# Pool engine start-up ordering between the `half_ones` fills and the row-index additions

A Trainium2 kernel in raw Bass, reviewed for correctness before it was run.

## The reference

~~~python
import numpy as np
import jax
import jax.numpy as jnp
def _softmax(x, axis=-1):
    return jax.nn.softmax(x, axis=axis)
def _gelu(x):
    return jax.nn.gelu(x, approximate=True)
def _silu(x):
    return jax.nn.silu(x)
def _sigmoid(x):
    return jax.nn.sigmoid(x)
def _layernorm(x, axis=-1, eps=1e-05):
    m = jnp.mean(x, axis=axis, keepdims=True)
    v = jnp.var(x, axis=axis, keepdims=True)
    return (x - m) / jnp.sqrt(v + eps)
def _scatter_add(tgt, idx, src, axis=0):
    return tgt.at[idx].add(src)
def _segment_sum(src, seg, n):
    return jax.ops.segment_sum(src, seg, n)
kernel_name = 'mk_dlrm_tower_d1_rec_r8_9929d6'
def setup_inputs(seed: int=0):
    np.random.seed(seed)
    _w = jnp.asarray
    def _rec_inputs():
        import jax
        import jax.numpy as jnp
        _tk = jax.random.key(seed)
        dense_ctx = jax.random.normal(jax.random.fold_in(_tk, 190), (1024, 16), jnp.float32)
        ids = jnp.stack([jax.random.randint(jax.random.fold_in(_tk, 200 + f), (1024,), 0, v, jnp.int32) for f, v in enumerate([12500, 1250, 125000, 12500, 12500, 12500, 1000, 125000, 125000, 12500, 1000, 1000, 1000, 1000, 1000, 1250, 125000, 1250, 1000, 125000, 125000, 125000, 1000, 1250, 1250, 12500, 1250, 1250, 1000, 1000, 1000, 1250])], axis=1)
        tbl_0 = 0.05 * jax.random.normal(jax.random.fold_in(_tk, 500 + 0), (12500, 32), jnp.float32)
        tbl_1 = 0.05 * jax.random.normal(jax.random.fold_in(_tk, 500 + 1), (1250, 32), jnp.float32)
        tbl_2 = 0.05 * jax.random.normal(jax.random.fold_in(_tk, 500 + 2), (125000, 32), jnp.float32)
        tbl_3 = 0.05 * jax.random.normal(jax.random.fold_in(_tk, 500 + 3), (12500, 32), jnp.float32)
        tbl_4 = 0.05 * jax.random.normal(jax.random.fold_in(_tk, 500 + 4), (12500, 32), jnp.float32)
        tbl_5 = 0.05 * jax.random.normal(jax.random.fold_in(_tk, 500 + 5), (12500, 32), jnp.float32)
        tbl_6 = 0.05 * jax.random.normal(jax.random.fold_in(_tk, 500 + 6), (1000, 32), jnp.float32)
        tbl_7 = 0.05 * jax.random.normal(jax.random.fold_in(_tk, 500 + 7), (125000, 32), jnp.float32)
        tbl_8 = 0.05 * jax.random.normal(jax.random.fold_in(_tk, 500 + 8), (125000, 32), jnp.float32)
        tbl_9 = 0.05 * jax.random.normal(jax.random.fold_in(_tk, 500 + 9), (12500, 32), jnp.float32)
        tbl_10 = 0.05 * jax.random.normal(jax.random.fold_in(_tk, 500 + 10), (1000, 32), jnp.float32)
        tbl_11 = 0.05 * jax.random.normal(jax.random.fold_in(_tk, 500 + 11), (1000, 32), jnp.float32)
        tbl_12 = 0.05 * jax.random.normal(jax.random.fold_in(_tk, 500 + 12), (1000, 32), jnp.float32)
        tbl_13 = 0.05 * jax.random.normal(jax.random.fold_in(_tk, 500 + 13), (1000, 32), jnp.float32)
        tbl_14 = 0.05 * jax.random.normal(jax.random.fold_in(_tk, 500 + 14), (1000, 32), jnp.float32)
        tbl_15 = 0.05 * jax.random.normal(jax.random.fold_in(_tk, 500 + 15), (1250, 32), jnp.float32)
        tbl_16 = 0.05 * jax.random.normal(jax.random.fold_in(_tk, 500 + 16), (125000, 32), jnp.float32)
        tbl_17 = 0.05 * jax.random.normal(jax.random.fold_in(_tk, 500 + 17), (1250, 32), jnp.float32)
        tbl_18 = 0.05 * jax.random.normal(jax.random.fold_in(_tk, 500 + 18), (1000, 32), jnp.float32)
        tbl_19 = 0.05 * jax.random.normal(jax.random.fold_in(_tk, 500 + 19), (125000, 32), jnp.float32)
        tbl_20 = 0.05 * jax.random.normal(jax.random.fold_in(_tk, 500 + 20), (125000, 32), jnp.float32)
        tbl_21 = 0.05 * jax.random.normal(jax.random.fold_in(_tk, 500 + 21), (125000, 32), jnp.float32)
        tbl_22 = 0.05 * jax.random.normal(jax.random.fold_in(_tk, 500 + 22), (1000, 32), jnp.float32)
        tbl_23 = 0.05 * jax.random.normal(jax.random.fold_in(_tk, 500 + 23), (1250, 32), jnp.float32)
        tbl_24 = 0.05 * jax.random.normal(jax.random.fold_in(_tk, 500 + 24), (1250, 32), jnp.float32)
        tbl_25 = 0.05 * jax.random.normal(jax.random.fold_in(_tk, 500 + 25), (12500, 32), jnp.float32)
        tbl_26 = 0.05 * jax.random.normal(jax.random.fold_in(_tk, 500 + 26), (1250, 32), jnp.float32)
        tbl_27 = 0.05 * jax.random.normal(jax.random.fold_in(_tk, 500 + 27), (1250, 32), jnp.float32)
        tbl_28 = 0.05 * jax.random.normal(jax.random.fold_in(_tk, 500 + 28), (1000, 32), jnp.float32)
        tbl_29 = 0.05 * jax.random.normal(jax.random.fold_in(_tk, 500 + 29), (1000, 32), jnp.float32)
        tbl_30 = 0.05 * jax.random.normal(jax.random.fold_in(_tk, 500 + 30), (1000, 32), jnp.float32)
        tbl_31 = 0.05 * jax.random.normal(jax.random.fold_in(_tk, 500 + 31), (1250, 32), jnp.float32)
        _rk = jax.random.fold_in(_tk, 7)
        W_top1 = 0.0830455 * jax.random.normal(jax.random.fold_in(_tk, 801), (145, 512), jnp.float32)
        W_top2 = 0.0441942 * jax.random.normal(jax.random.fold_in(_tk, 802), (512, 256), jnp.float32)
        W_top3 = 0.0625 * jax.random.normal(jax.random.fold_in(_tk, 803), (256, 1), jnp.float32)
        b_top1 = jnp.zeros((512,), jnp.float32)
        b_top2 = jnp.zeros((256,), jnp.float32)
        return (dense_ctx, ids, tbl_0, tbl_1, tbl_2, tbl_3, tbl_4, tbl_5, tbl_6, tbl_7, tbl_8, tbl_9, tbl_10, tbl_11, tbl_12, tbl_13, tbl_14, tbl_15, tbl_16, tbl_17, tbl_18, tbl_19, tbl_20, tbl_21, tbl_22, tbl_23, tbl_24, tbl_25, tbl_26, tbl_27, tbl_28, tbl_29, tbl_30, tbl_31, W_top1, b_top1, W_top2, b_top2, W_top3)
    dense_ctx, ids, tbl_0, tbl_1, tbl_2, tbl_3, tbl_4, tbl_5, tbl_6, tbl_7, tbl_8, tbl_9, tbl_10, tbl_11, tbl_12, tbl_13, tbl_14, tbl_15, tbl_16, tbl_17, tbl_18, tbl_19, tbl_20, tbl_21, tbl_22, tbl_23, tbl_24, tbl_25, tbl_26, tbl_27, tbl_28, tbl_29, tbl_30, tbl_31, W_top1, b_top1, W_top2, b_top2, W_top3 = _rec_inputs()
    def _L0_rec_setup():
        import jax, jax.numpy as jnp
        import numpy as np
        def _cin(x, Ws, bs):
            B, F, D = x.shape
            h = x
            directs = []
            n_layers = len(Ws)
            for i, (W, b) in enumerate(zip(Ws, bs)):
                O = W.shape[0]
                H = h.shape[1]
                z = jnp.einsum('bhd,bmd,ohm->bod', h, x, W.reshape(O, H, F))
                z = jax.nn.relu(z + b[None, :, None])
                if i < n_layers - 1:
                    half = O // 2
                    h, direct = (z[:, :half, :], z[:, half:, :])
                else:
                    direct = z
                directs.append(direct)
            out = jnp.concatenate(directs, axis=1)
            return jnp.sum(out, axis=-1)
        key = jax.random.key(seed)
        ks = jax.random.split(key, 4)
        B, F, D = (256, 32, 32)
        x = jax.random.normal(ks[0], (B, F, D), dtype=jnp.float32)
        W0 = jax.random.normal(ks[1], (128, 32 * F), dtype=jnp.float32) * 0.05
        W1 = jax.random.normal(ks[2], (128, 64 * F), dtype=jnp.float32) * 0.05
        W2 = jax.random.normal(ks[3], (1, 64 * F), dtype=jnp.float32) * 0.05
        return {'x': x, 'W0': W0, 'b0': jnp.zeros((128,), jnp.float32), 'W1': W1, 'b1': jnp.zeros((128,), jnp.float32), 'W2': W2, 'b2': jnp.zeros((1,), jnp.float32)}
    _L0_rec_all = _L0_rec_setup()
    _L0_rec_in = {k: v for k, v in _L0_rec_all.items() if k in ('W0', 'b0', 'W1', 'b1', 'W2', 'b2')}
    del _L0_rec_all
    return {'dense_ctx': dense_ctx, 'ids': ids, 'tbl_0': tbl_0, 'tbl_1': tbl_1, 'tbl_2': tbl_2, 'tbl_3': tbl_3, 'tbl_4': tbl_4, 'tbl_5': tbl_5, 'tbl_6': tbl_6, 'tbl_7': tbl_7, 'tbl_8': tbl_8, 'tbl_9': tbl_9, 'tbl_10': tbl_10, 'tbl_11': tbl_11, 'tbl_12': tbl_12, 'tbl_13': tbl_13, 'tbl_14': tbl_14, 'tbl_15': tbl_15, 'tbl_16': tbl_16, 'tbl_17': tbl_17, 'tbl_18': tbl_18, 'tbl_19': tbl_19, 'tbl_20': tbl_20, 'tbl_21': tbl_21, 'tbl_22': tbl_22, 'tbl_23': tbl_23, 'tbl_24': tbl_24, 'tbl_25': tbl_25, 'tbl_26': tbl_26, 'tbl_27': tbl_27, 'tbl_28': tbl_28, 'tbl_29': tbl_29, 'tbl_30': tbl_30, 'tbl_31': tbl_31, 'W_top1': W_top1, 'b_top1': b_top1, 'W_top2': W_top2, 'b_top2': b_top2, 'W_top3': W_top3, 'L0_rec_W0': _L0_rec_in['W0'], 'L0_rec_b0': _L0_rec_in['b0'], 'L0_rec_W1': _L0_rec_in['W1'], 'L0_rec_b1': _L0_rec_in['b1'], 'L0_rec_W2': _L0_rec_in['W2'], 'L0_rec_b2': _L0_rec_in['b2']}
def reference(dense_ctx, ids, tbl_0, tbl_1, tbl_2, tbl_3, tbl_4, tbl_5, tbl_6, tbl_7, tbl_8, tbl_9, tbl_10, tbl_11, tbl_12, tbl_13, tbl_14, tbl_15, tbl_16, tbl_17, tbl_18, tbl_19, tbl_20, tbl_21, tbl_22, tbl_23, tbl_24, tbl_25, tbl_26, tbl_27, tbl_28, tbl_29, tbl_30, tbl_31, W_top1, b_top1, W_top2, b_top2, W_top3, L0_rec_W0, L0_rec_b0, L0_rec_W1, L0_rec_b1, L0_rec_W2, L0_rec_b2):
    import jax
    import jax.numpy as jnp
    def _L0_rec_ref(x, W0, b0, W1, b1, W2, b2):
        import jax, jax.numpy as jnp
        import numpy as np
        def _cin(x, Ws, bs):
            B, F, D = x.shape
            h = x
            directs = []
            n_layers = len(Ws)
            for i, (W, b) in enumerate(zip(Ws, bs)):
                O = W.shape[0]
                H = h.shape[1]
                z = jnp.einsum('bhd,bmd,ohm->bod', h, x, W.reshape(O, H, F))
                z = jax.nn.relu(z + b[None, :, None])
                if i < n_layers - 1:
                    half = O // 2
                    h, direct = (z[:, :half, :], z[:, half:, :])
                else:
                    direct = z
                directs.append(direct)
            out = jnp.concatenate(directs, axis=1)
            return jnp.sum(out, axis=-1)
        return _cin(x, (W0, W1, W2), (b0, b1, b2))
    e = jnp.stack([tbl_0[ids[:, 0]], tbl_1[ids[:, 1]], tbl_2[ids[:, 2]], tbl_3[ids[:, 3]], tbl_4[ids[:, 4]], tbl_5[ids[:, 5]], tbl_6[ids[:, 6]], tbl_7[ids[:, 7]], tbl_8[ids[:, 8]], tbl_9[ids[:, 9]], tbl_10[ids[:, 10]], tbl_11[ids[:, 11]], tbl_12[ids[:, 12]], tbl_13[ids[:, 13]], tbl_14[ids[:, 14]], tbl_15[ids[:, 15]], tbl_16[ids[:, 16]], tbl_17[ids[:, 17]], tbl_18[ids[:, 18]], tbl_19[ids[:, 19]], tbl_20[ids[:, 20]], tbl_21[ids[:, 21]], tbl_22[ids[:, 22]], tbl_23[ids[:, 23]], tbl_24[ids[:, 24]], tbl_25[ids[:, 25]], tbl_26[ids[:, 26]], tbl_27[ids[:, 27]], tbl_28[ids[:, 28]], tbl_29[ids[:, 29]], tbl_30[ids[:, 30]], tbl_31[ids[:, 31]]], axis=1)
    z = _L0_rec_ref(e, L0_rec_W0, L0_rec_b0, L0_rec_W1, L0_rec_b1, L0_rec_W2, L0_rec_b2)
    z = z.reshape(z.shape[0], -1)
    h = jnp.concatenate([z, dense_ctx], axis=1)
    h = jnp.maximum(h @ W_top1 + b_top1, 0.0)
    h = jnp.maximum(h @ W_top2 + b_top2, 0.0)
    y = h @ W_top3
    return y
_drawn_inputs = setup_inputs
def setup_inputs(seed=0):
    import zlib
    import numpy as np
    out = dict(_drawn_inputs(seed))
    spreads = {'b_top1': (0.0, 2.0),
     'b_top2': (0.0, 0.447),
     'L0_rec_b0': (0.0, 0.1),
     'L0_rec_b1': (0.0, 0.1)}
    factors = {'tbl_0': 8.0,
     'tbl_1': 8.0,
     'tbl_2': 8.0,
     'tbl_3': 8.0,
     'tbl_4': 8.0,
     'tbl_5': 8.0,
     'tbl_6': 8.0,
     'tbl_7': 8.0,
     'tbl_8': 8.0,
     'tbl_9': 8.0,
     'tbl_10': 8.0,
     'tbl_11': 8.0,
     'tbl_12': 8.0,
     'tbl_13': 8.0,
     'tbl_14': 8.0,
     'tbl_15': 8.0,
     'tbl_16': 8.0,
     'tbl_17': 8.0,
     'tbl_18': 8.0,
     'tbl_19': 8.0,
     'tbl_20': 8.0,
     'tbl_21': 8.0,
     'tbl_22': 8.0,
     'tbl_23': 8.0,
     'tbl_24': 8.0,
     'tbl_25': 8.0,
     'tbl_26': 8.0,
     'tbl_27': 8.0,
     'tbl_28': 8.0,
     'tbl_29': 8.0,
     'tbl_30': 8.0,
     'tbl_31': 8.0,
     'L0_rec_W0': 8.0,
     'L0_rec_W1': 3.63,
     'L0_rec_W2': 8.0,
     'dense_ctx': 3.712}
    for name, (base, spread) in spreads.items():
        noise = np.random.default_rng([zlib.crc32(name.encode()), seed]).standard_normal(out[name].shape)
        drawn = base * np.exp(spread * noise) if base else spread * noise
        out[name] = jnp.asarray(drawn.astype(out[name].dtype))
    for name, factor in factors.items():
        out[name] = (out[name] * factor).astype(out[name].dtype)
    return out
~~~

## The kernel before

This version failed with a data race:

~~~text
RaceCondition: Serialization hazard (Pool instruction with Q7 core 0 writing SBUF partitions 64-79 then Pool instruction with Q7 core 4 writing SBUF partitions 64-79): the earlier instruction is Pool instruction #9 and engine Pool is only synchronized with Pool instructions through #7 when the current instruction issues; two Q7 cores both reading, or both writing, the same 16 SBUF partitions at the same time can corrupt data and hang the Pool engine (seen on trn2 hardware). Make the Pool engine wait for the earlier instruction's completion before it issues the current one.
Earlier instruction:
I-57 :  PL Memset out=[dt.float32@half_ones_set+2049:[[32, 64], [1, 1]]] mode=Const constant=1065353216  update:S[ones_ready]++1
Current instruction:
I-59 :  PL TensorTensor wait:S[ids_loaded]>=32 out=[dt.int32@rows_sb_set:[[32, 128], [1, 32]]] in=[dt.int32@ids_sb_set:[[256, 128], [1, 32]], dt.int32@base_sb_set:[[32, 128], [1, 32]]] op=AluOpType.add  update:S[rows_made]++1
~~~

~~~python
from contextlib import ExitStack
import concourse.bass as bass
from concourse import mybir
F32 = mybir.dt.float32
I32 = mybir.dt.int32
ALU = mybir.AluOpType
ACT = mybir.ActivationFunctionType
AX_X = mybir.AxisListType.X
P = 128
BANK = 512
BATCH, FIELDS, DIM = 1024, 32, 32
HID = 64
CHUNK = 1024
ROWS = CHUNK // DIM
CHUNKS = BATCH * DIM // CHUNK
QUADS = P // FIELDS
PART = CHUNK // QUADS
GATHERS = PART // DIM
ROLLS = 4
H_ROLL = 16
UNROLL = 4
RING = 8
T0, T1 = ROLLS, ROLLS * ROLLS
DENSE = 16
TOP1, TOP2 = 512, 256
M1, M2 = TOP1 // P, TOP2 // P
def x_shift(quad, b):
    return ROLLS * quad + b
def first0(c):
    return (c - 1) * (T0 + T1) + T0 if not isinstance(c, int) or c > 0 else 0
def first1(c):
    last = isinstance(c, int) and c == CHUNKS - 1
    return c * (T0 + T1) + T0 + (0 if last else T0)
def build_tower(nc, gather_ids, row_base, table, w0, w0_swapped, w1, w2, b0, b1, b2,
                dense_t, wt1a, wt1b, bt1, wt2, bt2, wt3, out):
    with ExitStack() as ctx:
        def sb(name, shape, dt=F32):
            return ctx.enter_context(nc.sbuf_tensor(name, shape, dt))
        def psum(name, cols):
            return ctx.enter_context(nc.psum_tensor(name, [P, cols], F32))
        def sem(name):
            return ctx.enter_context(nc.semaphore(name))
        x_dram = nc.dram_tensor("x_dram", [CHUNKS, 2, FIELDS, CHUNK], F32).ap()
        w0_sb = sb("w0_sb", [P, T0 + QUADS, P])
        w0_swap = sb("w0_swap", [P, T0 + QUADS, P])
        w1_sb = sb("w1_sb", [P, T1, P])
        w2_sb = sb("w2_sb", [P, QUADS, HID])
        b0_sb = sb("b0_sb", [P, 1])
        b1_sb = sb("b1_sb", [P, 1])
        b2_sb = sb("b2_sb", [P, 1])
        half_ones = sb("half_ones", [P, FIELDS])
        wt1a_sb = sb("wt1a_sb", [P, TOP1])
        wt1b_sb = sb("wt1b_sb", [1 + DENSE, TOP1])
        wt2_sb = sb("wt2_sb", [P, M1, TOP2])
        wt3_sb = sb("wt3_sb", [P, M2])
        bt1_sb = sb("bt1_sb", [P, M1])
        bt2_sb = sb("bt2_sb", [P, M2])
        ids_sb = sb("ids_sb", [P, CHUNKS * GATHERS], I32)
        base_sb = sb("base_sb", [P, UNROLL * GATHERS], I32)
        rows_sb = sb("rows_sb", [P, UNROLL * GATHERS], I32)
        gathered = sb("gathered", [P, UNROLL, PART])
        x_part = sb("x_part", [P, 2, PART])
        x_part16 = sb("x_part16", [P, 2, PART])
        x_base = sb("x_base", [P, 2, CHUNK])
        x_roll = sb("x_roll", [P, 2, ROLLS, CHUNK])
        h_roll = sb("h_roll", [P, 2, ROLLS, CHUNK])
        pairs16 = sb("pairs16", [P, 2, PART])
        prod = sb("prod", [P, RING, CHUNK])
        direct = sb("direct", [P, 2, CHUNK])
        h2 = sb("h2", [P, 2, BANK])
        h2v = sb("h2v", [P, UNROLL, BANK])
        z2_sb = sb("z2_sb", [P, BANK])
        z2_sum = sb("z2_sum", [P, CHUNKS // UNROLL * (BANK // DIM)])
        top_a = sb("top_a", [P, BATCH])
        top_b = sb("top_b", [1 + DENSE, BATCH])
        mlp1 = h_roll[:, 0, :, :]
        mlp2 = x_roll[:, 0, 0:M2, :]
        y_sb = sb("y_sb", [1, BATCH])
        z0_ps = psum("z0_ps", CHUNK)
        z1_ps = psum("z1_ps", CHUNK)
        v_ps = psum("v_ps", BANK)
        z2_ps = psum("z2_ps", BANK)
        mlp_ps = psum("mlp_ps", 2 * BANK)
        ids_loaded = sem("ids_loaded")
        rows_made = sem("rows_made")
        gather_done = [sem(f"gather_done{u}") for u in range(UNROLL)]
        x_stored = [sem(f"x_stored{s}") for s in range(2)]
        x_base_loaded = [sem(f"x_base_loaded{s}") for s in range(2)]
        x_roll_loaded = [[sem(f"x_roll_loaded{s}_{b}") for b in range(ROLLS)] for s in range(2)]
        w0_loaded = sem("w0_loaded")
        w1_loaded = sem("w1_loaded")
        mlp_loaded = sem("mlp_loaded")
        w0_ready = sem("w0_ready")
        ones_zeroed = sem("ones_zeroed")
        ones_ready = sem("ones_ready")
        pairs16_ready = sem("pairs16_ready")
        prod_ready = sem("prod_ready")
        prod_used = sem("prod_used")
        z0_done = sem("z0_done")
        z1_done = sem("z1_done")
        v_done = sem("v_done")
        z2_done = sem("z2_done")
        h1_ready = sem("h1_ready")
        h1_rolled = [sem(f"h1_rolled{s}") for s in range(2)]
        direct0_ready = sem("direct0_ready")
        direct1_ready = sem("direct1_ready")
        h2_ready = sem("h2_ready")
        h2v_ready = sem("h2v_ready")
        direct_summed = sem("direct_summed")
        z2_relu = sem("z2_relu")
        z2_summed = sem("z2_summed")
        z2_row = sem("z2_row")
        mlp_done = sem("mlp_done")
        mlp_relu = sem("mlp_relu")
        y_ready = sem("y_ready")
        y_stored = sem("y_stored")
        def wait(eng, s, value):
            if not isinstance(value, int) or value > 0:
                eng.wait_ge(s, value)
        def settled(eng, value):
            return value if isinstance(value, int) else eng.snap(eng.to_reg(value))
        def over_chunks(eng, step, tail_chunks=0):
            for u in range(UNROLL):
                step(u, u)
            with eng.Fori(1, CHUNKS // UNROLL - 1) as group:
                for u in range(UNROLL):
                    step(group * UNROLL + u, u)
            for u in range(UNROLL):
                step(CHUNKS - UNROLL + u, u)
        def is_last(c):
            return isinstance(c, int) and c == CHUNKS - 1
        block = ctx.enter_context(nc.Block())
        @block.gpsimd
        def _(pool):
            pool.dma_start(ids_sb[:, :], gather_ids).then_inc(ids_loaded, 16)
            pool.dma_start(base_sb[:, :], row_base).then_inc(ids_loaded, 16)
            nc.gpsimd.memset(half_ones[:, :], 0.0).then_inc(ones_zeroed, 1)
            pool.wait_ge(ones_zeroed, 1)
            nc.gpsimd.memset(half_ones[0:HID, 0:1], 1.0).then_inc(ones_ready, 1)
            nc.gpsimd.memset(half_ones[HID:P, 1:2], 1.0).then_inc(ones_ready, 1)
            pool.wait_ge(ids_loaded, 32)
            def gather_group(group):
                cols = UNROLL * GATHERS
                made = settled(pool, group + 1)
                for u in range(UNROLL):
                    wait(pool, gather_done[u], 16 * GATHERS * group)
                    if not isinstance(group, int):
                        pool.wait_ge(x_stored[u % 2], 16 * (group * UNROLL + u - UNROLL - u % 2 + 2))
                nc.gpsimd.tensor_tensor(rows_sb[:, :], ids_sb[:, bass.ds(group * cols, cols)], base_sb[:, :],
                                        ALU.add).then_inc(rows_made, 1)
                pool.wait_ge(ids_loaded, 32)
                pool.wait_ge(rows_made, made)
                for u in range(UNROLL):
                    for g in range(GATHERS):
                        col = u * GATHERS + g
                        nc.gpsimd.indirect_dma_start(
                            gathered[:, u, g * DIM:(g + 1) * DIM], None, table,
                            bass.IndirectOffsetOnAxis(ap=rows_sb[:, col:col + 1], axis=0),
                        ).then_inc(gather_done[u], 16)
            gather_group(0)
            with pool.Fori(1, CHUNKS // UNROLL) as group:
                gather_group(group)
        @block.sync
        def _(sp):
            def store_x(c, u):
                at = c * (2 * FIELDS * CHUNK)
                sp.wait_ge(gather_done[u], 16 * GATHERS * ((c - u) // UNROLL + 1) if isinstance(c, int)
                           else (c - u) * (16 * GATHERS // UNROLL) + 16 * GATHERS)
                for copy in range(2):
                    to = bass.AP(x_dram.tensor, at + copy * (FIELDS * CHUNK),
                                 [[PART, QUADS], [CHUNK, FIELDS], [1, PART]])
                    sp.dma_start(to, gathered[:, u, :]).then_inc(x_stored[u % 2], 16)
            def load_x(c, u):
                s = u % 2
                at = c * (2 * FIELDS * CHUNK)
                reuses = not isinstance(c, int) or c > 1
                stored = settled(sp, 16 * (c - s + 2))
                if reuses:
                    before = settled(sp, c - 1)
                    products0_before = settled(sp, first0(c - 2) + T0)
                    products1_before = [settled(sp, first1(c - 2) + ROLLS * (b + 1)) for b in range(ROLLS)]
                sp.wait_ge(x_stored[s], stored)
                if reuses:
                    sp.wait_ge(v_done, before)
                    sp.wait_ge(pairs16_ready, before)
                    sp.wait_ge(prod_ready, products0_before)
                sp.dma_start(x_base[:, s, :], bass.AP(x_dram.tensor, at, [[0, QUADS], [CHUNK, FIELDS], [1, CHUNK]])
                             ).then_inc(x_base_loaded[s], 16)
                sp.dma_start(x_part[:, s, :], bass.AP(x_dram.tensor, at,
                                                      [[PART, QUADS], [CHUNK, FIELDS], [1, PART]])
                             ).then_inc(x_base_loaded[s], 16)
                sp.dma_start(x_part16[:, s, :], bass.AP(x_dram.tensor, at + FIELDS // 2 * CHUNK,
                                                        [[PART, QUADS], [CHUNK, FIELDS], [1, PART]])
                             ).then_inc(x_base_loaded[s], 16)
                for b in range(ROLLS):
                    if reuses:
                        sp.wait_ge(prod_ready, products1_before[b])
                    src = bass.AP(x_dram.tensor, at + x_shift(0, b) * CHUNK,
                                  [[x_shift(1, 0) * CHUNK, QUADS], [CHUNK, FIELDS], [1, CHUNK]])
                    sp.dma_start(x_roll[:, s, b, :], src).then_inc(x_roll_loaded[s][b], 16)
            store_x(0, 0)
            def step(c, u):
                if not is_last(c):
                    store_x(c + 1, (u + 1) % UNROLL)
                load_x(c, u)
            over_chunks(sp, step)
        @block.vector
        def _(dve):
            dve.wait_ge(w0_loaded, 32)
            nc.vector.tensor_tensor(w0_sb[:, :, :], w0_sb[:, :, :], w0_swap[:, :, :], ALU.add).then_inc(w0_ready, 1)
            def product(n, slot, in0, in1):
                wait(dve, prod_used, n - RING + 1)
                nc.vector.tensor_tensor(prod[:, slot, :], in0, in1, ALU.mult).then_inc(prod_ready, 1)
            def products0(c, u):
                s = u % 2
                slot = 0 if isinstance(c, int) and c == 0 else (first0(u) if u else first0(UNROLL)) % RING
                dve.wait_ge(x_base_loaded[s], (c - s + 2) * 24)
                wait(dve, z0_done, c - 1)
                nc.vector.tensor_tensor(pairs16[:, s, :], x_part[:, s, :], x_part16[:, s, :], ALU.mult
                                        ).then_inc(pairs16_ready, 1)
                for b in range(ROLLS):
                    dve.wait_ge(x_roll_loaded[s][b], (c - s + 2) * 8)
                    product(first0(c) + b, (slot + b) % RING, x_base[:, s, :], x_roll[:, s, b, :])
            def layer2(c, u):
                dve.wait_ge(v_done, c + 1)
                dve.wait_ge(h2_ready, 2 * (c + 1))
                if not isinstance(c, int) or c >= UNROLL:
                    dve.wait_ge(z2_done, z2_group(c, u))
                nc.vector.tensor_tensor(h2v[:, u, :], v_ps[:, :], h2[:, u % 2, :], ALU.mult).then_inc(h2v_ready, 1)
            def sum_direct(c, u):
                dve.wait_ge(direct0_ready, c + 1)
                dve.wait_ge(direct1_ready, c + 1)
                nc.vector.tensor_reduce(top_a[:, bass.ds(c * ROWS, ROWS)],
                                        direct[:, u % 2, :].rearrange("p (r d) -> p r d", d=DIM),
                                        AX_X, ALU.add).then_inc(direct_summed, 1)
            def z2_group(c, u):
                return (c - u) // UNROLL if isinstance(c, int) else group_of[0]
            def sum_z2(group):
                dve.wait_ge(z2_relu, group + 1)
                cols = BANK // DIM
                nc.vector.tensor_reduce(z2_sum[:, bass.ds(group * cols, cols)],
                                        z2_sb[:, :].rearrange("p (r d) -> p r d", d=DIM),
                                        AX_X, ALU.add).then_inc(z2_summed, 1)
            def products1(c, u):
                s = u % 2
                slot = (first1(u) + (T0 if is_last(c) else 0)) % RING
                if is_last(c):
                    slot = first1(c) % RING
                dve.wait_ge(h1_ready, 2 * (c + 1))
                dve.wait_ge(h1_rolled[s], (c - s + 2) * (16 * (ROLLS - 1)))
                for b in range(ROLLS):
                    for a in range(ROLLS):
                        i = b * ROLLS + a
                        product(first1(c) + i, (slot + i) % RING, h_roll[:, s, a, :], x_roll[:, s, b, :])
                        if i == 6 and (not isinstance(c, int) or c > 0):
                            layer2(c - 1, (u - 1) % UNROLL)
                            sum_direct(c - 1, (u - 1) % UNROLL)
                        if i == T1 - 1 and u == 1 and (not isinstance(c, int) or c > UNROLL):
                            sum_z2(z2_group(c, u) - 1)
            group_of = [None]
            def step(c, u):
                if not is_last(c):
                    products0(c + 1, (u + 1) % UNROLL)
                products1(c, u)
            products0(0, 0)
            for u in range(UNROLL):
                step(u, u)
            with dve.Fori(1, CHUNKS // UNROLL - 1) as group:
                for u in range(UNROLL):
                    group_of[0] = group - 1 if u == 0 else group
                    c = group * UNROLL + u
                    if u == 1:
                        step_group = group
                    step(c, u)
            for u in range(UNROLL):
                step(CHUNKS - UNROLL + u, u)
            layer2(CHUNKS - 1, UNROLL - 1)
            sum_direct(CHUNKS - 1, UNROLL - 1)
            sum_z2(CHUNKS // UNROLL - 1)
        @block.tensor
        def _(pe):
            def mm(*args, **kw):
                return nc.tensor.matmul(*args, **kw)
            def accumulate(ps, n, slot, weights, start, stop):
                pe.wait_ge(prod_ready, n + 1)
                for j in range(CHUNK // BANK):
                    cols = slice(j * BANK, (j + 1) * BANK)
                    last = mm(ps[:, cols], weights, prod[:, slot, cols], start=start, stop=stop)
                last.then_inc(prod_used, 1)
                return last
            def layer0(c, u):
                s = u % 2
                slot = 0 if isinstance(c, int) and c == 0 else (first0(u) if u else first0(UNROLL)) % RING
                wait(pe, h1_ready, 2 * c)
                wait(pe, direct0_ready, c)
                accumulate(z0_ps, first0(c), slot, w0_sb[:, 0, :], True, False)
                pe.wait_ge(pairs16_ready, c + 1)
                for q in range(QUADS):
                    mm(z0_ps[:, q * PART:(q + 1) * PART], w0_sb[:, T0 + q, :], pairs16[:, s, :],
                       start=False, stop=False)
                for b in range(1, ROLLS):
                    accumulate(z0_ps, first0(c) + b, (slot + b) % RING, w0_sb[:, b, :], False, b == ROLLS - 1)
                pe.drain().then_inc(z0_done, 1)
            def layer2_v(c, u):
                wait(pe, h2v_ready, c)
                for q in range(QUADS):
                    half, at = divmod(q * PART, BANK)
                    last = mm(v_ps[half * HID:(half + 1) * HID, at:at + PART], w2_sb[:, q, :],
                              x_part[:, u % 2, :], start=True, stop=True)
                last.then_inc(v_done, 1)
            def layer2_sum(h2v_count, z2_relu_count):
                pe.wait_ge(h2v_ready, h2v_count)
                wait(pe, z2_relu, z2_relu_count)
                for u in range(UNROLL):
                    last = mm(z2_ps[FIELDS * u:FIELDS * (u + 1), :], half_ones[:, :], h2v[:, u, :],
                              start=True, stop=True)
                last.then_inc(z2_done, 1)
            def layer1(c, u, group):
                slot = first1(c) % RING if is_last(c) else first1(u) % RING
                wait(pe, h2_ready, 2 * c)
                wait(pe, direct1_ready, c)
                for i in range(T1):
                    last = accumulate(z1_ps, first1(c) + i, (slot + i) % RING, w1_sb[:, i, :], i == 0, i == T1 - 1)
                    if i == 4:
                        layer2_v(c, u)
                    if i == 11 and u == 0 and (not isinstance(c, int) or c > 0):
                        layer2_sum(c, group - 1)
                pe.drain().then_inc(z1_done, 1)
            def step(c, u, group):
                if not is_last(c):
                    layer0(c + 1, (u + 1) % UNROLL)
                layer1(c, u, group)
            pe.wait_ge(w0_ready, 1)
            layer0(0, 0)
            pe.wait_ge(w1_loaded, 32)
            pe.wait_ge(ones_ready, 2)
            for u in range(UNROLL):
                step(u, u, 0)
            with pe.Fori(1, CHUNKS // UNROLL - 1) as group:
                for u in range(UNROLL):
                    step(group * UNROLL + u, u, group)
            for u in range(UNROLL):
                step(CHUNKS - UNROLL + u, u, CHUNKS // UNROLL - 1)
            layer2_sum(CHUNKS, CHUNKS // UNROLL - 1)
            pe.wait_ge(mlp_loaded, 16 * 7)
            pe.wait_ge(direct_summed, CHUNKS)
            pe.wait_ge(z2_row, 16 * 2 * UNROLL)
            n = 0
            halves = BATCH // BANK
            for j in range(halves):
                for m in range(M1):
                    wait(pe, mlp_relu, n - 1)
                    to = mlp_ps[:, n % 2 * BANK:(n % 2 + 1) * BANK]
                    cols = slice(j * BANK, (j + 1) * BANK)
                    mm(to, wt1a_sb[:, m * P:(m + 1) * P], top_a[:, cols], start=True, stop=False)
                    mm(to, wt1b_sb[:, m * P:(m + 1) * P], top_b[:, cols], start=False, stop=True
                       ).then_inc(mlp_done, 1)
                    n += 1
            for j in range(halves):
                pe.wait_ge(mlp_relu, (j + 1) * M1)
                for m in range(M2):
                    wait(pe, mlp_relu, n - 1)
                    for k in range(M1):
                        last = mm(mlp_ps[:, n % 2 * BANK:(n % 2 + 1) * BANK], wt2_sb[:, k, m * P:(m + 1) * P],
                                  mlp1[:, k, j * BANK:(j + 1) * BANK], start=k == 0, stop=k == M1 - 1)
                    last.then_inc(mlp_done, 1)
                    n += 1
            for j in range(halves):
                pe.wait_ge(mlp_relu, halves * M1 + (j + 1) * M2)
                wait(pe, mlp_relu, n - 1)
                for k in range(M2):
                    last = mm(mlp_ps[0:1, n % 2 * BANK:(n % 2 + 1) * BANK], wt3_sb[:, k:k + 1],
                              mlp2[:, k, j * BANK:(j + 1) * BANK], start=k == 0, stop=k == M2 - 1)
                last.then_inc(mlp_done, 1)
                n += 1
        @block.scalar
        def _(act):
            act.dma_start(w0_sb[:, :, :], w0).then_inc(w0_loaded, 16)
            act.dma_start(w0_swap[:, :, :], w0_swapped).then_inc(w0_loaded, 16)
            act.dma_start(b0_sb[:, :], b0).then_inc(mlp_loaded, 16)
            act.dma_start(b1_sb[:, :], b1).then_inc(mlp_loaded, 16)
            act.dma_start(b2_sb[:, :], b2).then_inc(mlp_loaded, 16)
            act.dma_start(w1_sb[:, :, :], w1).then_inc(w1_loaded, 16)
            act.dma_start(w2_sb[:, :, :], w2).then_inc(w1_loaded, 16)
            act.wait_ge(mlp_loaded, 48)
            act.dma_start(wt1a_sb[:, :], wt1a).then_inc(mlp_loaded, 16)
            act.dma_start(wt1b_sb[:, :], wt1b).then_inc(mlp_loaded, 16)
            act.dma_start(wt2_sb[:, :, :], wt2).then_inc(mlp_loaded, 16)
            act.dma_start(wt3_sb[:, :], wt3).then_inc(mlp_loaded, 16)
            act.dma_start(bt1_sb[:, :], bt1).then_inc(mlp_loaded, 16)
            act.dma_start(bt2_sb[:, :], bt2).then_inc(mlp_loaded, 16)
            act.dma_start(top_b[1:1 + DENSE, :], dense_t).then_inc(mlp_loaded, 16)
            def relu0(c, u):
                s = u % 2
                act.wait_ge(z0_done, c + 1)
                if not isinstance(c, int) or c > 1:
                    act.wait_ge(prod_ready, first1(c - 2) + T1)
                for half in range(2):
                    nc.scalar.activation(h_roll[half * HID:(half + 1) * HID, s, 0, :], z0_ps[0:HID, :], ACT.Relu,
                                         bias=b0_sb[0:HID, :]).then_inc(h1_ready, 1)
                wait(act, direct_summed, c - 1)
                nc.scalar.activation(direct[0:HID, s, :], z0_ps[HID:P, :], ACT.Relu,
                                     bias=b0_sb[HID:P, :]).then_inc(direct0_ready, 1)
                act.wait_ge(h1_ready, 2 * (c + 1))
                for a in range(1, ROLLS):
                    r = H_ROLL * a
                    act.dma_start(h_roll[0:P - r, s, a, :], h_roll[r:P, s, 0, :]).then_inc(h1_rolled[s], 16)
                    act.dma_start(h_roll[P - r:P, s, a, :], h_roll[0:r, s, 0, :]).then_inc(h1_rolled[s], 16)
            def relu1(c, u):
                s = u % 2
                act.wait_ge(z1_done, c + 1)
                wait(act, h2v_ready, c - 1)
                for half in range(2):
                    nc.scalar.activation(h2[half * HID:(half + 1) * HID, s, :],
                                         z1_ps[0:HID, half * BANK:(half + 1) * BANK], ACT.Relu,
                                         bias=b1_sb[0:HID, :]).then_inc(h2_ready, 1)
                nc.scalar.activation(direct[HID:P, s, :], z1_ps[HID:P, :], ACT.Relu,
                                     bias=b1_sb[HID:P, :]).then_inc(direct1_ready, 1)
            def relu2(done, summed):
                act.wait_ge(z2_done, done)
                wait(act, z2_summed, summed)
                nc.scalar.activation(z2_sb[:, :], z2_ps[:, :], ACT.Relu, bias=b2_sb[:, :]).then_inc(z2_relu, 1)
            def step(c, u, group):
                if not is_last(c):
                    relu0(c + 1, (u + 1) % UNROLL)
                if u == 0 and (not isinstance(c, int) or c > 0):
                    relu2(group, group - 1)
                relu1(c, u)
            relu0(0, 0)
            for u in range(UNROLL):
                step(u, u, 0)
            with act.Fori(1, CHUNKS // UNROLL - 1) as group:
                for u in range(UNROLL):
                    step(group * UNROLL + u, u, group)
            for u in range(UNROLL):
                step(CHUNKS - UNROLL + u, u, CHUNKS // UNROLL - 1)
            relu2(CHUNKS // UNROLL, CHUNKS // UNROLL - 1)
            act.wait_ge(z2_summed, CHUNKS // UNROLL)
            row = top_b[0:1, :].rearrange("p (g u h r) -> p u h g r", u=UNROLL, h=2, r=BANK // DIM)
            for u in range(UNROLL):
                for half in range(2):
                    p = FIELDS * u + half
                    act.dma_start(row[:, u, half, :, :],
                                  z2_sum[p:p + 1, :].rearrange("p (g r) -> p g r", r=BANK // DIM)
                                  ).then_inc(z2_row, 16)
            act.wait_ge(mlp_loaded, 16 * 10)
            act.wait_ge(prod_ready, first1(CHUNKS - 1) + T1)
            n = 0
            halves = BATCH // BANK
            for j in range(halves):
                for m in range(M1):
                    act.wait_ge(mlp_done, n + 1)
                    nc.scalar.activation(mlp1[:, m, j * BANK:(j + 1) * BANK],
                                         mlp_ps[:, n % 2 * BANK:(n % 2 + 1) * BANK], ACT.Relu,
                                         bias=bt1_sb[:, m:m + 1]).then_inc(mlp_relu, 1)
                    n += 1
            for j in range(halves):
                for m in range(M2):
                    act.wait_ge(mlp_done, n + 1)
                    nc.scalar.activation(mlp2[:, m, j * BANK:(j + 1) * BANK],
                                         mlp_ps[:, n % 2 * BANK:(n % 2 + 1) * BANK], ACT.Relu,
                                         bias=bt2_sb[:, m:m + 1]).then_inc(mlp_relu, 1)
                    n += 1
            for j in range(halves):
                act.wait_ge(mlp_done, n + 1)
                nc.scalar.copy(y_sb[:, j * BANK:(j + 1) * BANK],
                               mlp_ps[0:1, n % 2 * BANK:(n % 2 + 1) * BANK]).then_inc(y_ready, 1)
                n += 1
            act.wait_ge(y_ready, halves)
            act.dma_start(out.rearrange("b o -> o b"), y_sb[:, :]).then_inc(y_stored, 16)
            act.wait_ge(y_stored, 16)
def lay_out(inputs):
    import numpy as np
    a = {k: np.asarray(v) for k, v in inputs.items()}
    tables = [a[f"tbl_{f}"] for f in range(FIELDS)]
    first_row = np.cumsum([0] + [t.shape[0] for t in tables[:-1]]).astype(np.int32)
    r = np.arange(P)
    quad, i = r // FIELDS, r % FIELDS
    arrays = {"table": np.concatenate(tables, axis=0)}
    arrays["gather_ids"] = a["ids"].reshape(CHUNKS, QUADS, GATHERS, FIELDS).transpose(1, 3, 0, 2).reshape(P, -1)
    arrays["row_base"] = np.repeat(first_row[i][:, None], UNROLL * GATHERS, axis=1)
    w0 = a["L0_rec_W0"].reshape(P, FIELDS, FIELDS)
    w0_tiles = np.zeros((P, T0 + QUADS, P), w0.dtype)
    w0_swapped = np.zeros_like(w0_tiles)
    for b in range(ROLLS):
        j = (i + x_shift(quad, b)) % FIELDS
        w0_tiles[:, b, :] = w0[:, i, j].T
        keep = r[i != j]
        w0_swapped[keep, b, :] = w0[:, j[keep], i[keep]].T
    low = np.arange(FIELDS // 2)
    for q in range(QUADS):
        w0_tiles[q * FIELDS + low, T0 + q, :] = w0[:, low, low + FIELDS // 2].T
        w0_swapped[q * FIELDS + low, T0 + q, :] = w0[:, low + FIELDS // 2, low].T
    arrays["w0"], arrays["w0_swapped"] = w0_tiles, w0_swapped
    w1 = a["L0_rec_W1"].reshape(P, HID, FIELDS)
    arrays["w1"] = np.stack([w1[:, (r + H_ROLL * k) % HID, (i + x_shift(quad, b)) % FIELDS].T
                             for b in range(ROLLS) for k in range(ROLLS)], axis=1)
    w2 = a["L0_rec_W2"].reshape(HID, FIELDS)
    w2_tiles = np.zeros((P, QUADS, HID), w2.dtype)
    for q in range(QUADS):
        w2_tiles[q * FIELDS:(q + 1) * FIELDS, q, :] = w2.T
    arrays["w2"] = w2_tiles
    arrays["b0"], arrays["b1"] = a["L0_rec_b0"][:, None], a["L0_rec_b1"][:, None]
    arrays["b2"] = np.repeat(a["L0_rec_b2"][:, None], P, axis=0)
    arrays["dense_t"] = a["dense_ctx"].T
    arrays["wt1a"], arrays["wt1b"] = a["W_top1"][:P], a["W_top1"][P:]
    arrays["bt1"] = a["b_top1"].reshape(M1, P).T
    arrays["wt2"] = a["W_top2"].reshape(M1, P, TOP2).transpose(1, 0, 2)
    arrays["bt2"] = a["b_top2"].reshape(M2, P).T
    arrays["wt3"] = a["W_top3"].reshape(M2, P).T
    return {k: np.ascontiguousarray(v) for k, v in arrays.items()}
_ORDER = ["gather_ids", "row_base", "table", "w0", "w0_swapped", "w1", "w2", "b0", "b1", "b2",
          "dense_t", "wt1a", "wt1b", "bt1", "wt2", "bt2", "wt3"]
def kernel(**inputs):
    import numpy as _np
    import concourse.bacc as _bacc
    from concourse import mybir as _mybir
    from concourse.bass_utils import run_bass_kernel_spmd as _run
    nc = _bacc.Bacc("TRN2", target_bir_lowering=False, num_devices=1)
    laid = lay_out(inputs)
    arrays, args = {}, []
    for name in _ORDER:
        arrays[f"in_{name}"] = laid[name]
        args.append(nc.dram_tensor(f"in_{name}", laid[name].shape, _mybir.dt.from_np(laid[name].dtype),
                                   kind="ExternalInput").ap())
    out = nc.dram_tensor("out_y", (BATCH, 1), _mybir.dt.from_np(_np.dtype("float32")), kind="ExternalOutput").ap()
    build_tower(nc, *args, out)
    r = _run(nc, [arrays], core_ids=[0])
    return r.results[0]["out_y"]
~~~

## The change

The Pool engine fills `half_ones` with three memsets and then begins computing table row numbers for the embedding gathers. The change makes Pool wait for completion of the last two fills before the first `tensor_tensor`. The Q7 cores that served the memset on partitions 64-127 can then no longer overlap the cores that serve the 128-partition add. The rest of the CIN and MLP pipeline is left as it was.

~~~diff
--- before.py
+++ after.py
@@ -138,8 +138,9 @@
             pool.wait_ge(ones_zeroed, 1)
             nc.gpsimd.memset(half_ones[0:HID, 0:1], 1.0).then_inc(ones_ready, 1)
             nc.gpsimd.memset(half_ones[HID:P, 1:2], 1.0).then_inc(ones_ready, 1)
             pool.wait_ge(ids_loaded, 32)
+            pool.wait_ge(ones_ready, 2)
             def gather_group(group):
                 cols = UNROLL * GATHERS
                 made = settled(pool, group + 1)
                 for u in range(UNROLL):
~~~

## The check

The check is the build for the chip, then a run in the instruction-level simulator with its race detector on. The run must end, and the outputs must be finite and agree with the reference within bounds. The ways it can end:

A. it passes
B. a data race: two accesses to the same memory (SBUF, PSUM or DRAM) that nothing orders, a PSUM bank conflict among them
C. a semaphore race: a wait that different increments can meet, or an increment or clear that is not ordered with a wait and can change what the wait sees
D. deadlock or hang: instructions wait on each other for ever, whether the build finds the cycle, the simulator stops, or the run times out
E. NaN or inf turns up in an output or on the way
F. wrong values: finite, but they differ from the reference by more than the check allows
G. a read of memory that was never written or still holds another tile's data, or an access out of bounds
H. the build refuses the kernel: no space, an operand or instruction that the hardware rules do not allow, or a check of the builder such as low-precision accumulation
I. the chip stops the program with an error

## The review, before the run

**Changed area.** The reported pair was the memset of `half_ones[HID:P, 1:2]` and the first add into `rows_sb`. Both later memsets increment `ones_ready`, nothing else does, and `pool.wait_ge(ones_ready, 2)` needs both. The first memset is covered by `ones_zeroed`. The two small memsets touch disjoint partitions. PE also waits for 2, and the semaphore is never cleared. Later adds are separated by `rows_made` and by all four `gather_done[u]`, so the hazard is closed.

**Gather and store.**
- `gather_done[u]` gains 8*16 = 128 per group, matching `16 * GATHERS * group`.
- `x_stored[s]` gains 32 per chunk, matching `16*(c-s+2)`. The store of chunk c+2 is issued only after SP has waited for chunk c, so the sums cannot mix. Pool rewrites `gathered` only after those stores.

**Loads.**
- `x_base_loaded[s]` gains 48 per chunk, against `(c-s+2)*24`.
- `x_roll_loaded[s][b]` gains 16, against `*8`.
- `h1_rolled[s]` gains 96, against `*48`.
- Slot reuse is held by `v_done`, `pairs16_ready` and `prod_ready`.

**Product ring.** `first0` gives 0, 4, 24, 44 and `first1` gives 8, 28, 48, with 624 for the last chunk. This matches the DVE and PE order. Four chunks are 80 products, 0 mod 8, so the static slots hold. `prod_used >= n-7` protects each slot.

**Deadlock.** PE at `i == 4` waits for `h2v_ready >= c`. DVE supplies it after product 6, and the eight-slot ring lets DVE get there. `layer2(c-1)` needs `relu1(c-1)`, whose inputs are already complete. The z2 chain closes with 8 sums, 8 relus and 8 reductions.

**PSUM.** Usage is 2+2+1+1+2 = 8 banks. z0, z1, v and z2 are rewritten only after their readers signal. The four v matmuls each start and stop. A later `start` clears bits but not data, and nothing accumulates there.

**Layout and numerics.** Shifts 0-15 plus `pairs16` cover each unordered field pair once. For layer 1, `4*quad+b` fixes the difference mod 16 and the roll picks one of four, so all 2048 pairs appear once. The z2 row rearrangement matches batch = 128g+32u+16h+r. All floating-point arithmetic is fp32. `z2_ps` is fully written before it is read.

**MLP loads: the least trusted place.** `mlp_loaded` receives ten DMAs. `b0`, `b1` and `b2` bring it to 48, and ACT waits for that. Then `wt1a`, `wt1b`, `wt2`, `wt3`, `bt1`, `bt2` and `dense_t` are issued with no wait between them, for a total of 160.

ACT later waits for `16 * 10`, but PE waits only for `pe.wait_ge(mlp_loaded, 16 * 7)`, which is 112. After the first 48, that needs only 64 of the 112 increments in flight, and any of the seven transfers can supply them. The Trainium skill's DMA page says that DMAs sharing a semaphore can fill one another's count and that completion is not FIFO per issuing engine.

PE then reads `wt1a_sb`, `wt1b_sb` and `top_b` for n = 0 and 1. `wait(pe, mlp_relu, n - 1)` emits nothing for those two, so ACT's 160 wait is not inherited. `z2_row` does not help, because ACT issues those DMAs before its `act.wait_ge(mlp_loaded, 16 * 10)`. Even if completion were in order, 112 would stop after `wt3` and leave `dense_t` uncovered.

In simulated time every load has long landed, so the values should be right. A detector that reasons by wait values should object, most directly to the ambiguous wait, otherwise to the uncovered read. A detector that credits every increment already seen would let it pass.

The corrected wait would be `16 * 10`.

Chances: A 0.33, B 0.17, C 0.41, D 0.02, E 0.01, F 0.02, G 0.02, H 0.01, I 0.01.

Forecast: C

## The result

The version failed with a semaphore race.

~~~text
SemaphoreRace: PE (I-2777) waits for semaphore $120 mlp_loaded >= 112, which can be met by Activation (I-2841) (incremented it to 80), Activation (I-2842) (incremented it to 96), Activation (I-2843) (incremented it to 112) and also by Activation (I-2844) (incremented it to 128), Activation (I-2845) (incremented it to 144), Activation (I-2846) (incremented it to 160): on hardware the wait may pass after either.
~~~

## The repair

A later version passed the same check. Against the failing version:

~~~diff
--- before.py
+++ after.py
@@ -89,6 +89,7 @@
         x_roll_loaded = [[sem(f"x_roll_loaded{s}_{b}") for b in range(ROLLS)] for s in range(2)]
         w0_loaded = sem("w0_loaded")
         w1_loaded = sem("w1_loaded")
+        biases_loaded = sem("biases_loaded")
         mlp_loaded = sem("mlp_loaded")
         w0_ready = sem("w0_ready")
         ones_zeroed = sem("ones_zeroed")
@@ -378,12 +379,11 @@
         def _(act):
             act.dma_start(w0_sb[:, :, :], w0).then_inc(w0_loaded, 16)
             act.dma_start(w0_swap[:, :, :], w0_swapped).then_inc(w0_loaded, 16)
-            act.dma_start(b0_sb[:, :], b0).then_inc(mlp_loaded, 16)
-            act.dma_start(b1_sb[:, :], b1).then_inc(mlp_loaded, 16)
-            act.dma_start(b2_sb[:, :], b2).then_inc(mlp_loaded, 16)
+            act.dma_start(b0_sb[:, :], b0).then_inc(biases_loaded, 16)
+            act.dma_start(b1_sb[:, :], b1).then_inc(biases_loaded, 16)
+            act.dma_start(b2_sb[:, :], b2).then_inc(biases_loaded, 16)
             act.dma_start(w1_sb[:, :, :], w1).then_inc(w1_loaded, 16)
             act.dma_start(w2_sb[:, :, :], w2).then_inc(w1_loaded, 16)
-            act.wait_ge(mlp_loaded, 48)
             act.dma_start(wt1a_sb[:, :], wt1a).then_inc(mlp_loaded, 16)
             act.dma_start(wt1b_sb[:, :], wt1b).then_inc(mlp_loaded, 16)
             act.dma_start(wt2_sb[:, :, :], wt2).then_inc(mlp_loaded, 16)
@@ -427,6 +427,7 @@
                 if u == 0 and (not isinstance(c, int) or c > 0):
                     relu2(group, group - 1)
                 relu1(c, u)
+            act.wait_ge(biases_loaded, 48)
             relu0(0, 0)
             for u in range(UNROLL):
                 step(u, u, 0)
@@ -444,7 +445,7 @@
                     act.dma_start(row[:, u, half, :, :],
                                   z2_sum[p:p + 1, :].rearrange("p (g r) -> p g r", r=BANK // DIM)
                                   ).then_inc(z2_row, 16)
-            act.wait_ge(mlp_loaded, 16 * 10)
+            act.wait_ge(mlp_loaded, 16 * 7)
             act.wait_ge(prod_ready, first1(CHUNKS - 1) + T1)
             n = 0
             halves = BATCH // BANK
~~~

## Which parts matter

Each of these was run through the same check:

- only the part of the repair at lines 92 to 92 (from `mlp_loaded = sem("mlp_loaded")`) of the failing version: failed with a semaphore race, as before
- only the part of the repair at lines 447 to 447 (from `act.wait_ge(mlp_loaded, 16 * 10)`) of the failing version: failed with a semaphore race, as before
- the repair without its part at lines 381 to 386 (from `act.dma_start(b0_sb[:, :], b0).then_inc(mlp_loaded, 16)`) of the failing version: deadlocked ("DeadlockException: Deadlock detected! / simulate(): machine quiescent with 5 timeline(s) still parked — deadlock: /   core 0 I-1671: parked on SemWait { wait: SyncWait { sync_type: semaphore, id: 132, ant_name: Some("h1_ready"), wait_mode: sem_ge_imm, wait_value: Some(2), wait_reg: None }, receive_overhead_ns: 12 }")
- the repair without its part at lines 430 to 430 (from `relu0(0, 0)`) of the failing version: failed with a data race ("RaceCondition: Single-core race (core 0) / READ(b0_sb) without proper synchronization with prior op WRITE(b0_sb) that updates biases_loaded to 16, but this READ only waited on biases_loaded >= 0. The prior op is SDMA packets on HWDGE queue of Activation (qActDynamicHW) engines 0,1,2,3,4,5,6,7,8,9,10,11,12,13,14,15 (#2 on engine 0). / Prior Instruction I-2834 : ACT DMACopy out=[dt.float32@b0_sb_set:[[1, 128], [1, 1]]] in=[dt.float32@in_b0_set:[[1, 128], [1, 1]]] queue=qActDynamicHW mode=Copy oob_is_err=True cce_op=AluOpType.bypass single_packet=False ant_")
- the repair without its part at lines 447 to 447 (from `act.wait_ge(mlp_loaded, 16 * 10)`) of the failing version: deadlocked ("DeadlockException: Deadlock detected! / simulate(): machine quiescent with 40 timeline(s) still parked — deadlock: /   core 0 I-2783: parked on DeviceAcquire { device: Engine { engine: PE, component: WAIT_STAGE }, role: OTHER, parts: DeviceParts { mask: 65535, mode: 0 } }")

## Why

The fault is one PE wait on a semaphore that ten DMAs share. It was in the kernel before the change. ACT issues the loads of `b0`, `b1` and `b2` on `mlp_loaded`, which brings it to 48, and holds there with `act.wait_ge(mlp_loaded, 48)`. It then issues seven more loads with no wait between them: `wt1a`, `wt1b`, `wt2`, `wt3`, `bt1`, `bt2`, `dense_t`. In code order they bring the count to 64, 80, 96, 112, 128, 144 and 160.

PE waits with `pe.wait_ge(mlp_loaded, 16 * 7)`, which is 112. That is the right total for seven loads, but the three bias loads are counted on the same semaphore. With 48 already in, PE needs only 64 more out of the 112 still to come, and any of the loads in flight can supply them.

The message says this: the wait "can be met by" the increments to 80, 96 and 112 "and also by" those to 128, 144 and 160. Even in strict code order, 112 is reached at `wt3`, three loads before `dense_t`. The first MLP matmuls read `top_b`, whose rows 1 to 16 `dense_t` fills. For n = 0 and 1, `wait(pe, mlp_relu, n - 1)` emits nothing, so ACT's later `act.wait_ge(mlp_loaded, 16 * 10)` does not stand in for the missing count.

The repair moves the three bias loads to `biases_loaded` and drops the wait for 48. `mlp_loaded` then totals 7 * 16 = 112, so PE's unchanged wait asks for every load and only the complete set can meet it. This cures the ordering and does not merely silence the check.

The runs of parts separate the roles.
- The declaration alone, or ACT's lowered wait alone, leaves the semaphore race.
- Moving the bias increments (lines 381 to 386) is the part that cures. Without it, nothing raises `biases_loaded`, and ACT parks at `act.wait_ge(biases_loaded, 48)`, which stands before `relu0(0, 0)`. That call holds the first increments of `h1_ready`. DVE reaches a wait for `h1_ready` of 2 in `products1(0, 0)`, and PE in its `layer0` for chunk 1. One such wait is in the message, which does not name its engine.
- The new wait before `relu0(0, 0)` replaces what the wait for 48 also did. Without it the run reports an unsynchronized read of `b0_sb`.
- Line 447 must follow the new total. Without it ACT waits for 160 where only 112 can come. That wait stands before ACT's MLP activations, so `mlp_relu` never rises. PE issues the first two groups, then needs `mlp_relu` of 1 for the third.

The added `pool.wait_ge(ones_ready, 2)` has nothing to do with this fault. The Pool hazard is no longer the reported failure, and the repaired version keeps that line and passes.

A smaller repair would be to make PE wait for `16 * 10` on the failing version (not run).

The evidence does not settle why the list begins at 80 and omits 64, nor whether the checker would also have reported the early reads of the MLP operands as a data race.

## On a chip

Harm is possible: the Trainium skill's page "DMA: Bandwidth & Descriptors" says that completion is not FIFO per issuing engine and that DMAs sharing a semaphore can fill one another's count, so the wait for 112 by itself lets PE read MLP operands or `top_b` before they land. In this kernel the loads are issued at start-up and PE waits for `direct_summed` of all chunks before its first MLP matmul, so the window is probably closed, though not by the wait on `mlp_loaded`. No chip run is shown.

## The review in hindsight

The review forecast C and named the wait in the message. The deciding step was counting increments per semaphore against each waiter separately: "After the first 48, that needs only 64 of the 112 increments in flight, and any of the seven transfers can supply them."

It then closed the two ways out. ACT's full wait is not inherited, because the `mlp_relu` wait is empty for n = 0 and 1, and `z2_row` is signalled by DMAs issued before ACT's wait for 160. It also saw that in-order completion would still leave `dense_t` uncovered, which shows the count itself to be wrong.

It did not stop at the changed Pool lines, which it found sound, and the fault lay far from them. What it left open was whether the detector credits increments already seen, and it kept 0.33 on A for that. The message settles it: the checker listed increments past the waited value as alternatives. The suggested wait of `16 * 10` fits the arithmetic but was not run. The runs show no flaw in the reasoning.

## What to carry to other kernels

For every semaphore fed by several DMAs, add up all increments from every issuer and compare each waiter's value with the total that can have been issued by that point, increments already landed included (here 160, not the 112 still in flight after the first 48). A wait below the full count of unordered DMAs names no particular transfer. Two waits on one semaphore with different totals, such as `16 * 7` and `16 * 10` here, deserve a look at once. When loads are moved to a new semaphore, every wait on the old one has to be recounted, and moved or changed where its count no longer fits: the three runs above that left out one part of the repair ended in a deadlock or a data race.
